# A change to a kernel

A Trainium2 kernel in raw Bass. Each change is traced through the code before it is run; then its result is given, and at the end why.

## The inputs

The reference program's inputs, by name, type and shape:

~~~text
x: float32 [16, 256, 128]
ctx_1024: float32 [16, 64, 128]
L0_xattn_Wq: float32 [128, 128]
L0_xattn_bq: float32 [128]
L0_xattn_Wk: float32 [128, 128]
L0_xattn_bk: float32 [128]
L0_xattn_Wv: float32 [128, 128]
L0_xattn_bv: float32 [128]
L0_xattn_Wo: float32 [128, 128]
L0_xattn_bo: float32 [128]
L0_ffn_Wr: float32 [128, 8]
L0_ffn_br: float32 [8]
L0_ffn_W1: float32 [8, 128, 512]
L0_ffn_b1: float32 [8, 512]
L0_ffn_W2: float32 [8, 512, 128]
L0_ffn_b2: float32 [8, 128]
~~~

## The kernel

This version passes the check below. Parts that the changes do not touch are left out, as marked.

~~~python
import numpy as np
import concourse.bass as bass
from concourse import mybir
from contextlib import ExitStack
F32 = mybir.dt.float32
F32R = mybir.dt.float32r
U32 = mybir.dt.uint32
ALU = mybir.AluOpType
ACT = mybir.ActivationFunctionType
AX_X = mybir.AxisListType.X
P = 128
HEADS = 16
SLOTS = 4
EPS = 1e-5
_WIDTHS = [("ident", P), ("wq_t", P), ("wk_t", P), ("wr", 8), ("bq_col", 1), ("bk_col", 1), ("head_mask", SLOTS),
           ("half_mask", 2), ("max_rows", 2), ("v_fill", 32), ("wv_t", P), ("wo_t", P),
           ("bv_rep", P), ("bo_row", P), ("br_row", 8)]
COL = {}
_at = 0
for _name, _w in _WIDTHS:
    COL[_name] = (_at, _at + _w)
    _at += _w
CONST_W = _at
FIRST_W = COL["wv_t"][0]
def xattn_moe_kernel(nc, x, ctx_t, consts, experts, out):
    B, TOK, D = x.shape
    KEYS = ctx_t.shape[2]
    QT = TOK // P
    HD = D // HEADS
    FC = 4
    F = FC * P
    NE = experts.shape[0]
    HALF = P // 2
    GROUPS = 4
    PAIRS = HEADS // 2
    SCALE = 1.0 / float(np.sqrt(np.float32(HD)))
    assert D == P and QT == 2 and 2 * KEYS == P and HD == 8 and SLOTS == 4 and B == 16
    with ExitStack() as ctx:
        def sb(name, shape, dt=F32):
            return ctx.enter_context(nc.sbuf_tensor(name, shape, dt))
        def psum(name):
            return ctx.enter_context(nc.psum_tensor(name, [P, 2, TOK], F32))
        def sem(name):
            return ctx.enter_context(nc.semaphore(name))
        QB = 3
# ... lines 46 to 50 left out
        eps_sb = sb("eps_sb", [P, QT])
        zeros = sb("zeros", [P, TOK])
        table_in = sb("table_in", [P, QT])
        stats1 = sb("stats1", [P, 2, QT, 6])
# ... lines 55 to 60 left out
        mv2 = sb("mv2", [P, 2, QT, 2])
        rstd2 = sb("rstd2", [P, 2, QT, 1])
        ve2 = sb("ve2", [P, 2, QT, 1])
        xn1 = sb("xn1", [P, B, QT, D])
        xn1_t = sb("xn1_t", [P, TOK])
        q_parts = sb("q_parts", [P, 2, 2, TOK], F32R)
        q_stack = sb("q_stack", [P, QB, SLOTS, TOK], F32R)
        k_parts = sb("k_parts", [P, 2, B * KEYS], F32R)
        k_stack = sb("k_stack", [P, SLOTS, B * KEYS])
        k_all = sb("k_all", [P, SLOTS, B * KEYS], F32R)
        k_diag = sb("k_diag", [P, SLOTS, B, 2, KEYS], F32R)
        v_all = sb("v_all", [P, B, PAIRS, 2 * HD, 2])
        negmax = sb("negmax", [P, 2, QT, HEADS])
        negmax_t = sb("negmax_t", [HEADS, 2, TOK], F32R)
        probs_t = sb("probs_t", [P, PAIRS, TOK])
        heads_sb = sb("heads_sb", [P, 2, TOK])
        numer = sb("numer", [P, 2, TOK])
        denom = sb("denom", [P, 2, TOK])
        inv_sum = sb("inv_sum", [P, TOK])
        attn_t = sb("attn_t", [P, TOK])
        bo_all = sb("bo_all", [P, D])
        x_bo = sb("x_bo", [P, 2, QT, D])
        x1 = sb("x1", [P, 3, QT, D])
        x1_b2 = sb("x1_b2", [P, QT, D])
        xn2 = sb("xn2", [P, 2, QT, D])
        xn2_t = sb("xn2_t", [P, 2, TOK])
        tok_sum = sb("tok_sum", [P, 2])
        route = sb("route", [1, NE])
        route_top = sb("route_top", [1, 8])
        expert_id = sb("expert_id", [1, 2, 8], U32)
        EW = F + FC + F + D
        ew = sb("ew", [P, 2, EW])
        hid_t = sb("hid_t", [P, FC, TOK])
        y_sb = sb("y_sb", [P, 2, QT, D])
        bank_a, bank_b, bank_c, bank_d, bank_e, bank_f, bank_g, bank_q = [psum(f"bank_{k}") for k in "abcdefgq"]
        MAX_BANK = [bank_a, bank_b, bank_c, bank_d]
        SCORE_BANK = [bank_e, bank_f, bank_a, bank_b]
        UP_BANK = [bank_c, bank_d]
        def const(name):
            a, b = COL[name]
            return cst[:, a:b]
        def const_col(name, k):
            a = COL[name][0] + k
            return cst[:, a:a + 1]
        def b1_of(par, c):
            return ew[:, par, F + c:F + c + 1]
        def w2_of(par, c):
            return ew[:, par, F + FC + c * D:F + FC + (c + 1) * D]
        def b2_of(par):
            return ew[:, par, F + FC + F:EW]
        def flat(bank):
            return bank.rearrange("p a t -> p (a t)")
        XLOADS = [0, 1, 2, 4, 10, B]
        PIECE = 4
        CLOADS = [0, 4, 8, B]
        STATS_AT = {-3: (0,), -2: (1,), 0: (2, 3), 1: (4, 5), 2: (6, 7), **{t: (t + 5,) for t in range(3, B - 5)}}
        SCALE_AT = {-3: ((0, 1),), -2: ((1, 2),), 0: ((2, 3),), 1: ((3, 4),), 2: ((4, 6),), 3: ((6, 8),),
                    **{t: ((t + 4, t + 5),) for t in range(4, B - 4)}}
        XN_AT = {1: (3,), 2: (4,), 3: (5,), 4: (6, 7), **{t: (t + 3,) for t in range(5, B - 3)}}
        LATE = 1
        ENDING = 2
        V_AT = {1: 1, 2: 2, 3: 3}
        FILLERS = {1: 2, 2: 1, 3: 1, 4: 2}
        RAMP = 5
        def late(n):
            return n < LATE
        def ending(n):
            return n >= ENDING
        ON_DVE = 2
# ... lines 130 to 134 left out
        max_in = [sem(f"max_in{k}") for k in range(QB)]
# ... lines 136 to 148 left out
        st1_done = sem("st1_done")
        max_done = sem("max_done")
        qlo_done = sem("qlo_done")
        inv_done = sem("inv_done")
# ... lines 153 to 164 left out
        qhi_done = sem("qhi_done")
        maxt_done = sem("maxt_done")
        hid_done = sem("hid_done")
        exp_done = sem("exp_done")
        heads_out = sem("heads_out")
        xn2t_done = sem("xn2t_done")
        k_proj = sem("k_proj")
        v_proj = sem("v_proj")
        bv_proj = sem("bv_proj")
        tr1_done = sem("tr1_done")
        q_proj = sem("q_proj")
        smax_done = sem("smax_done")
        tmax_done = sem("tmax_done")
        s_done = sem("s_done")
        pv_done = sem("pv_done")
        o_proj = sem("o_proj")
        tr2_done = sem("tr2_done")
        logit_done = sem("logit_done")
        up_done = sem("up_done")
        down_done = sem("down_done")
        zeros_set = sem("zeros_set")
        half_set = sem("half_set")
        kzero_pool = sem("kzero_pool")
        nm1_done = sem("nm1_done")
        shift1_done = sem("shift1_done")
        kdiag_done = sem("kdiag_done")
        vfill_done = sem("vfill_done")
        ve1_done = sem("ve1_done")
        rstd1_done = sem("rstd1_done")
        ve2_done = sem("ve2_done")
        rstd2_done = sem("rstd2_done")
        xn2_done = sem("xn2_done")
        attn_done = sem("attn_done")
        xbo_done = sem("xbo_done")
        x1b2_done = sem("x1b2_done")
        STEPS = range(-3, B + 6)
        def maxt_bank(n):
            return bank_d if n < RAMP else bank_f
        def live(n):
            return 0 <= n < B
        KGROUPS = [(0, PIECE), (PIECE, 2 * PIECE), (2 * PIECE, B)]
        def k_bank(g):
            return flat(bank_f) if g == 2 else bank_g[:, 1, :]
        def k_cols(g):
            return slice(KGROUPS[g][0] * KEYS, KGROUPS[g][1] * KEYS)
        def v_bank(c):
            return bank_g[:, c // 3, :]
        def cols_of(c):
            return slice(c * PIECE * KEYS, (c + 1) * PIECE * KEYS)
        block = ctx.enter_context(nc.Block())
        @block.sync
        def _(sp):
            def load_x(k):
                a, b = XLOADS[k], XLOADS[k + 1]
                sp.dma_start(x_sb[:, a:b], x[a:b].rearrange("b (p q) d -> p b q d", q=QT)).then_inc(x_in[k], 16)
# ... lines 220 to 223 left out
            def stack_k(g):
                cols = k_cols(g)
                if g == 0:
                    sp.wait_ge(kzero_dve, 1)
                else:
                    sp.wait_ge(kzero_pool, 1)
                sp.wait_ge(khi_done, g + 1)
                for row in range(2):
                    sp.dma_start(k_stack[row::4, :, cols], k_parts[:, 0, cols].bitcast(F32)
                                 ).then_inc(kstack_in[g], 16)
                sp.wait_ge(klo_done, g + 1)
                sp.dma_start(k_stack[2::4, :, cols], k_parts[:, 1, cols].bitcast(F32)).then_inc(kstack_in[g], 16)
            def stack_q_high(n):
                buf = n % QB
                sp.wait_ge(qhi_done, n + 1)
                if n <= 1:
                    sp.wait_ge(qzero_done, n + 1)
                if n == 2:
                    sp.wait_ge(qzero_pool, 1)
                if n >= QB:
                    sp.wait_ge(s_done, GROUPS * (n - QB + 1))
                for row in (0, 2):
                    sp.dma_start(q_stack[row::4, buf].bitcast(F32), q_parts[:, n % 2, 0, :].bitcast(F32)
                                 ).then_inc(qstack_in[buf], 16)
            def stack_q_low(n):
                buf = n % QB
                sp.wait_ge(qlo_done, n + 1)
                sp.dma_start(q_stack[1::4, buf].bitcast(F32), q_parts[:, n % 2, 1, :].bitcast(F32)
                             ).then_inc(qstack_in[buf], 16)
            def stack_max(n):
                buf = n % QB
                sp.wait_ge(maxt_done, n + 1)
                if n >= QB:
                    sp.wait_ge(s_done, GROUPS * (n - QB + 1))
                sp.dma_start(q_stack[3::32, buf].bitcast(F32), negmax_t[:, n % 2, :].bitcast(F32)
                             ).then_inc(max_in[buf], 16)
            def split_heads(n):
                sp.wait_ge(heads_out, n + 1)
                if n >= 2:
                    sp.wait_ge(inv_done, n - 1)
                sp.dma_start(denom[:, n % 2], heads_sb[1::2]).then_inc(denom_in, 16)
                if n >= 2:
                    sp.wait_ge(attn_done, n - 1)
                sp.dma_start(numer[:, n % 2], heads_sb[0::2]).then_inc(numer_in, 16)
            def load_expert(n):
                par = n % 2
                sp.wait_ge(id_done, n + 1)
                if n >= 2:
                    sp.wait_ge(down_done, n - 1)
                    sp.wait_ge(x1b2_done, n - 1)
                e = sp.value_load(expert_id[0:1, par, 0:1], min_val=0, max_val=NE - 1)
                for a, b, landed in ((0, F + FC, up_in), (F + FC, EW, down_in)):
                    sp.dma_start(ew[:, par, a:b], experts[bass.ds(e, 1), :, a:b].rearrange("o p c -> p (o c)")
                                 ).then_inc(landed[par], 16)
            def store_y(n):
                par = n % 2
                sp.wait_ge(y_done, n + 1)
                sp.dma_start(out[n:n + 1].rearrange("b (p q) d -> p (b q d)", q=QT),
                             y_sb[:, par].rearrange("p q d -> p (q d)")).then_inc(y_out[par], 16)
            for t in STEPS:
                if live(t - 6):
                    store_y(t - 6)
                if live(t - 2):
                    split_heads(t - 2)
                if live(t + 1) and t < RAMP:
                    stack_q_high(t + 1)
                if live(t - 4) and not late(t - 4):
                    load_expert(t - 4)
                if live(t):
                    stack_max(t)
                if live(t + 1) and t >= RAMP:
                    stack_q_high(t + 1)
                if live(t + 1):
# ... lines 297 to 312 left out
        def _(pool):
# ... lines 314 to 318 left out
            def zero_q():
                nc.gpsimd.memset(q_stack[:, 2].bitcast(F32), 0.0).then_inc(qzero_pool, 1)
            def scale1(a, b):
                group = slice(a, b)
                def like(c):
                    return c[:].unsqueeze(1).unsqueeze(3).to_broadcast([P, b - a, QT, 1])
# ... lines 325 to 351 left out
            def diag_k(c, h):
                some = slice(PIECE * c, PIECE * (c + 1))
                pool.wait_ge(kstack_in[min(c, 2)], 16 * 3)
                nc.gpsimd.tensor_scalar(k_diag[:, :, some, h, :],
                                        k_stack[:, :, cols_of(c)].rearrange("p s (b k) -> p s b k", k=KEYS),
                                        const_col("half_mask", h), const_col("max_rows", h), ALU.mult, ALU.add
                                        ).then_inc(kdiag_done, 1)
            def fill_v(c):
                mine = v_all[:, PIECE * c:PIECE * (c + 1)].rearrange("p b c r k -> p (b c) (r k)")
                nc.gpsimd.tensor_copy(mine, const("v_fill").unsqueeze(1).to_broadcast([P, PIECE * PAIRS, 32])
                                      ).then_inc(vfill_done, 1)
            def add_bo(n):
                if n == 0:
                    pool.wait_ge(bo_done, 1)
                if n >= 2:
                    pool.wait_ge(x1_done, n - 1)
                nc.gpsimd.tensor_tensor(x_bo[:, n % 2], x_sb[:, n],
                                        bo_all[:].unsqueeze(1).to_broadcast([P, QT, D]), ALU.add
                                        ).then_inc(xbo_done, 1)
            def normalise_heads(n):
                pool.wait_ge(inv_done, n + 1)
                pool.wait_ge(numer_in, 16 * (n + 1))
                if n >= 1:
                    pool.wait_ge(o_proj, n)
                nc.gpsimd.tensor_tensor(attn_t[:], numer[:, n % 2], inv_sum[:], ALU.mult).then_inc(attn_done, 1)
            def add_b2(n):
                par = n % 2
                pool.wait_ge(down_in[par], 16 * (n // 2 + 1))
                if n >= 1:
                    pool.wait_ge(y_done, n)
                nc.gpsimd.tensor_tensor(x1_b2[:], x1[:, n % 3], b2_of(par).unsqueeze(1).to_broadcast([P, QT, D]),
                                        ALU.add).then_inc(x1b2_done, 1)
# ... lines 384 to 414 left out
        def _(act):
            act.dma_start(cst[:, 0:FIRST_W], consts[:, 0:FIRST_W]).then_inc(cst_in[0], 16)
            act.dma_start(cst[:, FIRST_W:], consts[:, FIRST_W:]).then_inc(cst_in[1], 16)
            for k in (1, 2):
                some = slice(CLOADS[k], CLOADS[k + 1])
                act.dma_start(ctx_sb[:, some], ctx_t[some].rearrange("b p k -> p b k")).then_inc(ctx_in[k], 16)
            act.wait_ge(half_set, 1)
            nc.scalar.activation(table_in[:], minus_half[:], ACT.Exp)
            def high_k(g):
                act.wait_ge(k_proj, g + 1)
                nc.scalar.activation(k_parts[:, 0, k_cols(g)], k_bank(g), ACT.Identity, bias=const("bk_col")
                                     ).then_inc(khi_done, 1)
            def place_k(c, slots):
                act.wait_ge(khi_done, min(c, 2) + 1)
                for m in slots:
                    nc.scalar.activation(k_all[:, m, cols_of(c)], k_parts[:, 0, cols_of(c)].bitcast(F32), ACT.Copy,
                                         scale=const_col("head_mask", m)).then_inc(kall_act, 1)
            def v_of(c):
                act.wait_ge(v_proj, c + 1)
                act.wait_ge(vfill_done, c + 1)
                for h in range(2):
                    rows = slice(HALF * h, HALF * (h + 1))
                    mine = v_all[rows, PIECE * c:PIECE * (c + 1)].rearrange("p b c r k -> p (b c) r k")
                    nc.scalar.copy(mine[:, :, HD * h:HD * (h + 1), 0],
                                   v_bank(c)[rows].rearrange("p (c d) -> p c d", d=HD)).then_inc(v_act, 1)
            def normalise_x(n):
                act.wait_ge(shift1_done, n + 1 - ON_DVE)
                for q in range(QT):
                    nc.scalar.activation(xn1[:, n, q, :], x_sb[:, n, q, :], ACT.Identity, bias=shift1[:, n, q, :],
                                         scale=rstd1[:, n, q, :]).then_inc(xn1_act, 1)
            def high_q(n):
                par = n % 2
                act.wait_ge(q_proj, n + 1)
                if n >= 2:
                    act.wait_ge(qstack_in[(n - 2) % QB], 48 * ((n - 2) // QB + 1))
                    act.wait_ge(smax_done, n - 1)
                nc.scalar.activation(q_parts[:, par, 0, :], bank_q[:, 1, :], ACT.Identity,
                                     bias=const("bq_col")).then_inc(qhi_done, 1)
            def exp_group(n, g):
                act.wait_ge(s_done, GROUPS * n + g + 1)
                if g == 0 and n >= 1:
                    act.wait_ge(pv_done, n)
                nc.scalar.activation(probs_t[:, 2 * g:2 * g + 2, :], SCORE_BANK[g][:], ACT.Exp,
                                     scale=SCALE).then_inc(exp_done, 1)
            def copy_heads(n):
                act.wait_ge(pv_done, n + 1)
                if n >= 1:
                    act.wait_ge(numer_in, 16 * n)
                    act.wait_ge(denom_in, 16 * n)
                nc.scalar.copy(heads_sb[:], bank_g[:]).then_inc(heads_out, 1)
            def xn2_transposed(n):
                par = n % 2
                act.wait_ge(tr2_done, n + 1)
                if n >= 2:
                    act.wait_ge(up_done, 2 * (n - 1))
                    act.wait_ge(logit_done, n - 1)
                nc.scalar.activation(xn2_t[:, par, :], bank_f[:, 0, :], ACT.Identity,
                                     accum_out=tok_sum[:, par:par + 1]).then_inc(xn2t_done, 1)
            def max_transposed(n):
                par = n % 2
                act.wait_ge(tmax_done, n + 1)
                if n >= 2:
                    act.wait_ge(max_in[(n - 2) % QB], 16 * ((n - 2) // QB + 1))
                nc.scalar.copy(negmax_t[:, par, :], maxt_bank(n)[0:HEADS, 0, :]).then_inc(maxt_done, 1)
            def xn1_transposed(n):
                act.wait_ge(tr1_done, n + 1)
                if n >= 1:
                    act.wait_ge(q_proj, n)
                nc.scalar.copy(xn1_t[:], bank_e[:, 0, :]).then_inc(xn1t_done, 1)
            def relu(n, half):
                par = n % 2
                if half == 0:
                    act.wait_ge(up_in[par], 16 * (n // 2 + 1))
                    if n >= 1:
                        act.wait_ge(down_done, n)
                for c in (2 * half, 2 * half + 1):
                    act.wait_ge(up_done, 2 * n + half + 1)
                    nc.scalar.activation(hid_t[:, c, :], UP_BANK[half][:, c % 2, :], ACT.Relu,
                                         bias=b1_of(par, c)).then_inc(hid_done, 1)
            for t in STEPS:
# ... lines 495 to 499 left out
                if live(t - 2):
                    copy_heads(t - 2)
                if live(t + 1) and t < RAMP:
                    xn1_transposed(t + 1)
                    high_q(t + 1)
                if t == 0:
                    high_k(1)
                if live(t - 4) and late(t - 4):
                    xn2_transposed(t - 4)
                if live(t - 1):
                    exp_group(t - 1, 0)
                    exp_group(t - 1, 1)
                if live(t) and t < RAMP:
                    max_transposed(t)
                if live(t - 1):
                    exp_group(t - 1, 2)
                    exp_group(t - 1, 3)
                if t == 0:
                    v_of(0)
                    normalise_x(2)
                    high_k(2)
                    place_k(1, range(SLOTS))
                if t in V_AT:
                    v_of(V_AT[t])
                if live(t + 1) and t >= RAMP:
                    high_q(t + 1)
                if live(t - 5):
                    relu(t - 5, 0)
                    if live(t):
                        max_transposed(t)
                    relu(t - 5, 1)
                for n in XN_AT.get(t, ()):
                    normalise_x(n)
                if live(t + 2) and t >= RAMP - 1:
                    xn1_transposed(t + 2)
                if t in (5, 6):
                    place_k(2, (2 * t - 10, 2 * t - 9))
                if t in (7, 8):
                    place_k(3, (2 * t - 14, 2 * t - 13))
                if live(t - 3) and ending(t - 3):
                    xn2_transposed(t - 3)
        @block.tensor
        def _(pe):
            ident = const("ident")
            def keep_busy(bank, times):
                for _ in range(times):
                    nc.tensor.matmul(bank[:, 1, :], zeros[:, 0:P], zeros[:], start=True, stop=True)
            pe.wait_ge(zeros_set, 1)
            keep_busy(bank_f, 4)
            pe.wait_ge(cst_in[0], 16)
            def project_k(g):
                pe.wait_ge(ctx_in[g], 16)
                if g == 1:
                    pe.wait_ge(klo_done, 1)
                if g == 2:
                    pe.wait_ge(bo_done, 1)
                nc.tensor.matmul(k_bank(g), const("wk_t"), ctx_sb[:, KGROUPS[g][0]:KGROUPS[g][1]],
                                 start=True, stop=True).then_inc(k_proj, 1)
            def project_v(c):
                if c == 0:
                    pe.wait_ge(cst_in[1], 16)
                    pe.wait_ge(klo_done, 2)
                if c == 1:
                    pe.wait_ge(klo_done, 2)
                    pe.wait_ge(v_act, 2)
                if c >= 2:
                    pe.wait_ge(heads_out, c - 1)
                if c == 3:
                    pe.wait_ge(x1_done, 1)
                for k in range(PIECE):
                    for h in range(2):
                        mm = nc.tensor.matmul(v_bank(c)[HALF * h:HALF * (h + 1), k * HALF:(k + 1) * HALF],
                                              ctx_sb[:, PIECE * c + k, :], const("wv_t")[:, HALF * h:HALF * (h + 1)],
                                              start=True, stop=True, tile_position=(0, HALF * h))
                mm.then_inc(v_proj, 1)
            def project_bv():
                pe.wait_ge(cst_in[1], 16)
                nc.tensor.matmul(bank_f[:, 0, 0:P], const("bv_rep"), const("wo_t"), start=True, stop=True
                                 ).then_inc(bv_proj, 1)
            def scores_for_max(n):
                par = n % 2
                pe.wait_ge(qhi_done, n + 1)
                pe.wait_ge(kall_dve, 1)
                pe.wait_ge(kall_act, 4 * (n // PIECE) + 1)
                if n >= 1:
                    pe.wait_ge(max_done, 4 * n)
                if 1 <= n <= RAMP:
                    pe.wait_ge(maxt_done, n)
                if n >= 2:
                    pe.wait_ge(exp_done, GROUPS * (n - 1))
                if n >= 6:
                    pe.wait_ge(hid_done, 4 * (n - 5))
                for q in range(QT):
                    for tile in range(4):
                        rows = slice(32 * tile, 32 * (tile + 1))
                        mm = nc.tensor.matmul(MAX_BANK[tile][:, q, :], q_parts[rows, par, 0, q * P:(q + 1) * P],
                                              k_all[rows, :, n * KEYS:(n + 1) * KEYS], start=True, stop=True,
                                              tile_position=(32 * tile, 0))
                mm.then_inc(smax_done, 1)
            def heads_product(n):
                if live(n - 4):
                    pe.wait_ge(y_done, n - 3)
                elif live(n - 2):
                    pe.wait_ge(x1_done, n - 1)
                if n >= 1:
# ... lines 605 to 607 left out
                if n in (1, 2):
                    pe.wait_ge(v_act, 4 + 2 * n)
                pe.wait_ge(exp_done, GROUPS * (n + 1))
                for c in range(PAIRS):
                    tile, a = c % 4, c // 4
                    mm = nc.tensor.matmul(bank_g[32 * tile:32 * (tile + 1), a, :],
                                          v_all[:, n, c].rearrange("p r k -> p (r k)"), probs_t[:, c, :],
                                          start=True, stop=True, tile_position=(0, 32 * tile))
                mm.then_inc(pv_done, 1)
            def logits(n):
                par = n % 2
                pe.wait_ge(xn2t_done, n + 1)
                if late(n) and n + 4 < RAMP:
                    pe.wait_ge(qlo_done, n + 6)
                elif live(n + 4):
                    pe.wait_ge(qlo_done, n + 5)
                if n >= 1:
                    pe.wait_ge(route_done, n)
                nc.tensor.matmul(bank_q[0:1, 0, 0:NE], tok_sum[:, par:par + 1], const("wr"),
                                 start=True, stop=True).then_inc(logit_done, 1)
            def scores_t(n):
                buf = n % QB
                pe.wait_ge(qstack_in[buf], 48 * (n // QB + 1))
                pe.wait_ge(max_in[buf], 16 * (n // QB + 1))
                if n < 3 * PIECE:
                    pe.wait_ge(kdiag_done, 2 * (n // PIECE + 1))
                else:
                    pe.wait_ge(kdiag_done, 8)
                if n == 0:
                    pe.wait_ge(klo_done, 3)
                pe.wait_ge(xn1t_done, min(n + 3, B))
                for shalf in range(2):
                    if shalf == 0 and n >= 3:
                        pe.wait_ge(xn2t_done, n - 2)
                    if shalf == 1 and live(n + 1):
                        pe.wait_ge(max_done, 4 * (n + 1) + 2)
                    for low in range(2):
                        for i in range(2):
                            rows = slice(HALF * i, HALF * (i + 1))
                            slot = 2 * shalf + low
                            mm = nc.tensor.matmul(SCORE_BANK[2 * shalf + i][:, low, :],
                                                  k_diag[rows, slot, n].rearrange("p h k -> p (h k)"),
                                                  q_stack[rows, buf, slot, :], start=True, stop=True)
                            if low == 1:
                                mm.then_inc(s_done, 1)
            def project_o(n):
                pe.wait_ge(attn_done, n + 1)
                if live(n + 1):
                    pe.wait_ge(heads_out, n + 2)
                elif live(n - 3):
                    pe.wait_ge(y_done, n - 2)
                for q in range(QT):
                    mm = nc.tensor.matmul(bank_g[:, 0, q * P:(q + 1) * P], attn_t[:, q * P:(q + 1) * P],
                                          const("wo_t"), start=True, stop=True)
                mm.then_inc(o_proj, 1)
            def project_q(n):
                pe.wait_ge(xn1t_done, n + 1)
                if n >= 1:
                    pe.wait_ge(qlo_done, n)
                if n <= RAMP:
                    if live(n - 6):
                        pe.wait_ge(route_done, n - 5)
                elif live(n - 5):
                    pe.wait_ge(route_done, n - 4)
                nc.tensor.matmul(bank_q[:, 1, :], const("wq_t"), xn1_t[:], start=True, stop=True
                                 ).then_inc(q_proj, 1)
            def transpose_max(n):
                par = n % 2
                pe.wait_ge(max_done, 4 * (n + 1))
                if n >= RAMP:
                    pe.wait_ge(exp_done, GROUPS * (n - 1) + 2)
                for q in range(QT):
                    mm = nc.tensor.transpose(maxt_bank(n)[0:HEADS, 0, q * P:(q + 1) * P], negmax[:, par, q, :], ident)
                mm.then_inc(tmax_done, 1)
            def up(n, half):
                par = n % 2
                if half == 0:
                    pe.wait_ge(up_in[par], 16 * (n // 2 + 1))
                if live(n + 5):
                    pe.wait_ge(max_done, 4 * (n + 5) + 3 + half)
                elif n >= 1:
                    pe.wait_ge(hid_done, 4 * (n - 1) + 2 * half + 2)
                for c in (2 * half, 2 * half + 1):
                    mm = nc.tensor.matmul(UP_BANK[half][:, c % 2, :], ew[:, par, c * P:(c + 1) * P],
                                          xn2_t[:, par, :], start=True, stop=True)
                mm.then_inc(up_done, 1)
            def transpose1(n):
                if n < ON_DVE:
                    pe.wait_ge(xn1_dve, QT * (n + 1))
                else:
                    pe.wait_ge(xn1_act, QT * (n + 1 - ON_DVE))
                if live(n - 3):
                    pe.wait_ge(exp_done, GROUPS * (n - 3) + 1)
                if n >= 1:
                    pe.wait_ge(xn1t_done, n)
                for q in range(QT):
                    mm = nc.tensor.transpose(bank_e[:, 0, q * P:(q + 1) * P], xn1[:, n, q, :], ident)
                mm.then_inc(tr1_done, 1)
            def down(n, half):
                par = n % 2
                if half == 0:
                    pe.wait_ge(down_in[par], 16 * (n // 2 + 1))
                    if live(n + 2):
                        pe.wait_ge(x1_done, n + 3)
                    elif n >= 1:
                        pe.wait_ge(y_done, n)
                pe.wait_ge(hid_done, 4 * n + 2 * half + 2)
                for c in (2 * half, 2 * half + 1):
                    for q in range(QT):
                        mm = nc.tensor.matmul(bank_g[:, 0, q * P:(q + 1) * P], hid_t[:, c, q * P:(q + 1) * P],
                                              w2_of(par, c), start=(c == 0 and q == 0), stop=(c == FC - 1),
                                              skip_group_check=True)
                if half == 1:
                    mm.then_inc(down_done, 1)
            def transpose2(n):
                par = n % 2
                pe.wait_ge(xn2_done, QT * (n + 1))
                if live(n + 3) and n + 3 >= RAMP:
                    pe.wait_ge(maxt_done, n + 4)
                elif live(n + 2):
                    pe.wait_ge(exp_done, GROUPS * (n + 2) + 2)
                else:
                    pe.wait_ge(xn2t_done, n)
                for q in range(QT):
                    mm = nc.tensor.transpose(bank_f[:, 0, q * P:(q + 1) * P], xn2[:, par, q, :], ident)
                mm.then_inc(tr2_done, 1)
            for t in STEPS:
                if t == -2:
                    project_k(0)
                    keep_busy(bank_f, 2)
                if live(t):
                    scores_for_max(t)
# ... lines 740 to 743 left out
                if t == 0:
                    keep_busy(bank_e, 1)
                if live(t + 1) and t < RAMP:
                    transpose1(t + 1)
                    if 2 <= t < RAMP - 1:
                        keep_busy(bank_f, 1)
                    project_q(t + 1)
                if t == -1:
                    project_bv()
                if t == 0:
                    project_k(1)
                if t == 3:
                    project_o(0)
                if live(t - 4) and late(t - 4):
                    transpose2(t - 4)
                if live(t - 4) and not late(t - 4):
                    logits(t - 4)
                if live(t - 1):
                    scores_t(t - 1)
                if t == 0:
                    keep_busy(bank_e, 2)
                if live(t) and t < RAMP:
                    transpose_max(t)
                if t == 0:
                    project_v(0)
                    project_k(2)
                if t in V_AT:
                    project_v(V_AT[t])
                if live(t - 3) and t > 3:
                    project_o(t - 3)
                if t in FILLERS:
                    keep_busy(bank_c, FILLERS[t])
                if live(t - 4) and late(t - 4):
                    logits(t - 4)
                if live(t + 1) and t >= RAMP:
                    project_q(t + 1)
                if live(t - 5):
                    up(t - 5, 0)
                    if live(t):
                        transpose_max(t)
                    up(t - 5, 1)
                if live(t + 2) and t >= RAMP - 1:
                    transpose1(t + 2)
                if live(t - 5):
                    down(t - 5, 0)
                    down(t - 5, 1)
                if live(t - 3) and ending(t - 3):
                    transpose2(t - 3)
        @block.vector
        def _(dve):
            nc.vector.memset(k_stack[:, :, 0:4 * KEYS], 0.0).then_inc(kzero_dve, 1)
            nc.vector.memset(q_stack[:, 0].bitcast(F32), 0.0).then_inc(qzero_done, 1)
            def low_k(g):
                dve.wait_ge(khi_done, g + 1)
                nc.vector.scalar_tensor_tensor(
                    out=k_parts[:, 1, k_cols(g)], in0=k_bank(g), scalar=const("bk_col"),
                    in1=k_parts[:, 0, k_cols(g)].bitcast(F32), op0=ALU.add, op1=ALU.subtract).then_inc(klo_done, 1)
            def place_k():
                dve.wait_ge(khi_done, 1)
                for m in range(3):
                    st = nc.vector.tensor_scalar(k_all[:, m, cols_of(0)], k_parts[:, 0, cols_of(0)].bitcast(F32),
                                                 const_col("head_mask", m), None, ALU.mult)
                st.then_inc(kall_dve, 1)
            def add_bias_rows():
                dve.wait_ge(bv_proj, 1)
                nc.vector.tensor_tensor(bo_all[:], bank_f[:, 0, 0:P], const("bo_row"), ALU.add).then_inc(bo_done, 1)
            def normalise_x(n):
                dve.wait_ge(rstd1_done, n + 1)
                for q in range(QT):
                    nc.vector.tensor_scalar(xn1[:, n, q, :], x_sb[:, n, q, :], mv1[:, n, q, 0:1],
                                            rstd1[:, n, q, :], ALU.subtract, ALU.mult).then_inc(xn1_dve, 1)
            def add_y(n):
                par = n % 2
                dve.wait_ge(down_done, n + 1)
                dve.wait_ge(x1b2_done, n + 1)
                if n >= 2:
                    dve.wait_ge(y_out[par], 16 * (n // 2))
                nc.vector.tensor_tensor(y_sb[:, par], bank_g[:, 0, :].rearrange("p (q d) -> p q d", q=QT),
                                        x1_b2[:], ALU.add).then_inc(y_done, 1)
            def reduce_max(n, tiles):
                par = n % 2
                if tiles[0] == 0:
                    dve.wait_ge(smax_done, n + 1)
                    if n >= 2:
                        dve.wait_ge(tmax_done, n - 1)
                for tile in tiles:
                    nc.vector.tensor_reduce(negmax[:, par, :, SLOTS * tile:SLOTS * (tile + 1)],
                                            MAX_BANK[tile][:].rearrange("p q (s k) -> p q s k", k=KEYS),
                                            AX_X, ALU.max, negate=True).then_inc(max_done, 1)
            def route_logits(n):
                dve.wait_ge(logit_done, n + 1)
                if n >= 1:
                    dve.wait_ge(id_done, n)
                nc.vector.scalar_tensor_tensor(out=route[:], in0=bank_q[0:1, 0, 0:NE], scalar=1.0 / TOK,
                                               in1=const("br_row")[0:1], op0=ALU.mult, op1=ALU.add
                                               ).then_inc(route_done, 1)
            def route_best(n):
                dve.wait_ge(route_done, n + 1)
                nc.vector.max(route_top[:], route[:]).then_inc(top_done, 1)
                dve.wait_ge(top_done, n + 1)
                if n >= 2:
                    dve.wait_ge(up_in[n % 2], 16 * (n // 2))
                nc.vector.max_index(expert_id[:, n % 2, :], route_top[:], route[:]).then_inc(id_done, 1)
            def add_x1(n):
                par = n % 2
                dve.wait_ge(o_proj, n + 1)
                dve.wait_ge(xbo_done, n + 1)
                if n >= 3:
                    dve.wait_ge(x1b2_done, n - 2)
                nc.vector.tensor_tensor(x1[:, n % 3], bank_g[:, 0, :].rearrange("p (q d) -> p q d", q=QT),
                                        x_bo[:, par], ALU.add).then_inc(x1_done, 1)
            def stats2_of(n):
                par = n % 2
                dve.wait_ge(x1_done, n + 1)
                for q in range(QT):
                    st = nc.vector.bn_stats(stats2[:, par, q, :], x1[:, n % 3, q, :])
                st.then_inc(st2_raw, 1)
                dve.wait_ge(st2_raw, n + 1)
                if n >= 2:
                    dve.wait_ge(xn2_done, QT * (n - 1))
                for q in range(QT):
                    st = nc.vector.bn_aggr(mv2[:, par, q, :], stats2[:, par, q, :])
                st.then_inc(st2_done, 1)
            def stats1_of(n):
                par = n % 2
                for k, first in enumerate(XLOADS[:-1]):
                    if n == first:
                        dve.wait_ge(x_in[k], 16)
                for q in range(QT):
                    st = nc.vector.bn_stats(stats1[:, par, q, :], x_sb[:, n, q, :])
                st.then_inc(st1_raw, 1)
                dve.wait_ge(st1_raw, n + 1)
                for q in range(QT):
                    st = nc.vector.bn_aggr(mv1[:, n, q, :], stats1[:, par, q, :])
                st.then_inc(st1_done, 1)
            def low_q(n):
                par = n % 2
                dve.wait_ge(qhi_done, n + 1)
                if n >= 2:
                    dve.wait_ge(qstack_in[(n - 2) % QB], 48 * ((n - 2) // QB + 1))
                nc.vector.scalar_tensor_tensor(
                    out=q_parts[:, par, 1, :], in0=bank_q[:, 1, :], scalar=const("bq_col"),
                    in1=q_parts[:, par, 0, :].bitcast(F32), op0=ALU.add, op1=ALU.subtract
                ).then_inc(qlo_done, 1)
            def invert_sums(n):
                dve.wait_ge(denom_in, 16 * (n + 1))
                if n >= 1:
                    dve.wait_ge(attn_done, n)
                nc.vector.reciprocal(inv_sum[:], denom[:, n % 2]).then_inc(inv_done, 1)
            for t in STEPS:
                if t == -2:
                    normalise_x(0)
                    dve.wait_ge(cst_in[0], 16)
                    place_k()
                if t == -1:
                    low_k(0)
                    normalise_x(1)
                if live(t - 6):
                    add_y(t - 6)
                if live(t):
                    reduce_max(t, (0, 1))
                if live(t - 4) and not late(t - 4):
                    route_logits(t - 4)
                if t == 1:
                    low_k(2)
                if live(t):
                    reduce_max(t, (2, 3))
                if live(t - 4) and not late(t - 4):
                    route_best(t - 4)
                if live(t + 1) and 0 <= t < RAMP:
                    low_q(t + 1)
                if t == 0:
                    low_k(1)
                    nc.vector.memset(q_stack[:, 1].bitcast(F32), 0.0).then_inc(qzero_done, 1)
                if live(t - 3):
                    add_x1(t - 3)
                    stats2_of(t - 3)
                if live(t - 4) and late(t - 4):
                    route_logits(t - 4)
                    route_best(t - 4)
                if live(t + 1) and t >= RAMP:
                    low_q(t + 1)
                for n in STATS_AT.get(t, ()):
                    stats1_of(n)
                if t == -1:
                    low_q(0)
                    dve.wait_ge(cst_in[1], 16)
                    add_bias_rows()
                if live(t - 2):
                    invert_sums(t - 2)
_ARGS = ["x", "ctx_t", "consts", "experts"]
def kernel(**inputs):
# ... lines 936 to 939 left out
    B, TOK, D = x.shape
    KEYS = ctx.shape[1]
    W1, W2 = a["L0_ffn_W1"], a["L0_ffn_W2"]
    NE, _, F = W1.shape
    HD = D // HEADS
    f32 = np.float32
    feature = np.arange(D).reshape(2, 2, SLOTS, HD)
    rows_of = feature.transpose(0, 1, 3, 2).reshape(D)
    by_slot = feature.reshape(2, 2, 2, 2, HD)
# ... lines 949 to 975 left out
    ], axis=2)
# ... lines 977 to 979 left out
    for name in _ARGS:
        v = np.ascontiguousarray(arrays[name])
        in_map[f"in_{name}"] = v
        args.append(nc.dram_tensor(f"in_{name}", v.shape, mybir.dt.from_np(v.dtype), kind="ExternalInput").ap())
    args.append(nc.dram_tensor("out_y", x.shape, F32, kind="ExternalOutput").ap())
# ... lines 985 to 988 left out
~~~

## The check

Each version is built for the chip and then run in the instruction-level simulator with its race detector on. The run must end, and the outputs must be finite and agree with the reference within bounds. A version can fail by a data race, a semaphore race, a deadlock, NaN or inf, wrong values, a read of memory that it has not written, or a refusal by the build. The simulator fills memory that was never written with NaN and refuses most reads of bytes that still belong to an earlier tile.

## Change 1, to the kernel above

~~~diff
--- before.py
+++ after.py
@@ -70,8 +70,8 @@
         k_all = sb("k_all", [P, SLOTS, B * KEYS], F32R)
         k_diag = sb("k_diag", [P, SLOTS, B, 2, KEYS], F32R)
         v_all = sb("v_all", [P, B, PAIRS, 2 * HD, 2])
-        negmax = sb("negmax", [P, 2, QT, HEADS])
-        negmax_t = sb("negmax_t", [HEADS, 2, TOK], F32R)
+        negmax = sb("negmax", [P, 2, HEADS, QT])
+        negmax_t = sb("negmax_t", [2 * HEADS, 2, P])
         probs_t = sb("probs_t", [P, PAIRS, TOK])
         heads_sb = sb("heads_sb", [P, 2, TOK])
         numer = sb("numer", [P, 2, TOK])
@@ -174,7 +174,6 @@
         tr1_done = sem("tr1_done")
         q_proj = sem("q_proj")
         smax_done = sem("smax_done")
-        tmax_done = sem("tmax_done")
         s_done = sem("s_done")
         pv_done = sem("pv_done")
         o_proj = sem("o_proj")
@@ -198,8 +197,6 @@
         xbo_done = sem("xbo_done")
         x1b2_done = sem("x1b2_done")
         STEPS = range(-3, B + 6)
-        def maxt_bank(n):
-            return bank_d if n < RAMP else bank_f
         def live(n):
             return 0 <= n < B
         KGROUPS = [(0, PIECE), (PIECE, 2 * PIECE), (2 * PIECE, B)]
@@ -255,8 +252,8 @@
                 sp.wait_ge(maxt_done, n + 1)
                 if n >= QB:
                     sp.wait_ge(s_done, GROUPS * (n - QB + 1))
-                sp.dma_start(q_stack[3::32, buf].bitcast(F32), negmax_t[:, n % 2, :].bitcast(F32)
-                             ).then_inc(max_in[buf], 16)
+                sp.dma_start(q_stack[3::32, buf].rearrange("p s (q t) -> p (s q) t", q=QT).bitcast(F32),
+                             negmax_t[:, n % 2, :]).then_inc(max_in[buf], 16)
             def split_heads(n):
                 sp.wait_ge(heads_out, n + 1)
                 if n >= 2:
@@ -470,12 +467,6 @@
                     act.wait_ge(logit_done, n - 1)
                 nc.scalar.activation(xn2_t[:, par, :], bank_f[:, 0, :], ACT.Identity,
                                      accum_out=tok_sum[:, par:par + 1]).then_inc(xn2t_done, 1)
-            def max_transposed(n):
-                par = n % 2
-                act.wait_ge(tmax_done, n + 1)
-                if n >= 2:
-                    act.wait_ge(max_in[(n - 2) % QB], 16 * ((n - 2) // QB + 1))
-                nc.scalar.copy(negmax_t[:, par, :], maxt_bank(n)[0:HEADS, 0, :]).then_inc(maxt_done, 1)
             def xn1_transposed(n):
                 act.wait_ge(tr1_done, n + 1)
                 if n >= 1:
@@ -509,8 +500,6 @@
                 if live(t - 1):
                     exp_group(t - 1, 0)
                     exp_group(t - 1, 1)
-                if live(t) and t < RAMP:
-                    max_transposed(t)
                 if live(t - 1):
                     exp_group(t - 1, 2)
                     exp_group(t - 1, 3)
@@ -525,8 +514,6 @@
                     high_q(t + 1)
                 if live(t - 5):
                     relu(t - 5, 0)
-                    if live(t):
-                        max_transposed(t)
                     relu(t - 5, 1)
                 for n in XN_AT.get(t, ()):
                     normalise_x(n)
@@ -583,8 +570,6 @@
                 pe.wait_ge(kall_act, 4 * (n // PIECE) + 1)
                 if n >= 1:
                     pe.wait_ge(max_done, 4 * n)
-                if 1 <= n <= RAMP:
-                    pe.wait_ge(maxt_done, n)
                 if n >= 2:
                     pe.wait_ge(exp_done, GROUPS * (n - 1))
                 if n >= 6:
@@ -671,14 +656,6 @@
                     pe.wait_ge(route_done, n - 4)
                 nc.tensor.matmul(bank_q[:, 1, :], const("wq_t"), xn1_t[:], start=True, stop=True
                                  ).then_inc(q_proj, 1)
-            def transpose_max(n):
-                par = n % 2
-                pe.wait_ge(max_done, 4 * (n + 1))
-                if n >= RAMP:
-                    pe.wait_ge(exp_done, GROUPS * (n - 1) + 2)
-                for q in range(QT):
-                    mm = nc.tensor.transpose(maxt_bank(n)[0:HEADS, 0, q * P:(q + 1) * P], negmax[:, par, q, :], ident)
-                mm.then_inc(tmax_done, 1)
             def up(n, half):
                 par = n % 2
                 if half == 0:
@@ -722,9 +699,7 @@
             def transpose2(n):
                 par = n % 2
                 pe.wait_ge(xn2_done, QT * (n + 1))
-                if live(n + 3) and n + 3 >= RAMP:
-                    pe.wait_ge(maxt_done, n + 4)
-                elif live(n + 2):
+                if live(n + 2):
                     pe.wait_ge(exp_done, GROUPS * (n + 2) + 2)
                 else:
                     pe.wait_ge(xn2t_done, n)
@@ -762,8 +737,6 @@
                     scores_t(t - 1)
                 if t == 0:
                     keep_busy(bank_e, 2)
-                if live(t) and t < RAMP:
-                    transpose_max(t)
                 if t == 0:
                     project_v(0)
                     project_k(2)
@@ -772,6 +745,7 @@
                 if live(t - 3) and t > 3:
                     project_o(t - 3)
                 if t in FILLERS:
+                    pe.wait_ge(max_done, 4 * t + 3)
                     keep_busy(bank_c, FILLERS[t])
                 if live(t - 4) and late(t - 4):
                     logits(t - 4)
@@ -779,8 +753,6 @@
                     project_q(t + 1)
                 if live(t - 5):
                     up(t - 5, 0)
-                    if live(t):
-                        transpose_max(t)
                     up(t - 5, 1)
                 if live(t + 2) and t >= RAMP - 1:
                     transpose1(t + 2)
@@ -825,11 +797,20 @@
                 if tiles[0] == 0:
                     dve.wait_ge(smax_done, n + 1)
                     if n >= 2:
-                        dve.wait_ge(tmax_done, n - 1)
+                        dve.wait_ge(maxt_done, n - 1)
                 for tile in tiles:
-                    nc.vector.tensor_reduce(negmax[:, par, :, SLOTS * tile:SLOTS * (tile + 1)],
+                    nc.vector.tensor_reduce(negmax[:, par, SLOTS * tile:SLOTS * (tile + 1)].rearrange("p s q -> p q s"),
                                             MAX_BANK[tile][:].rearrange("p q (s k) -> p q s k", k=KEYS),
                                             AX_X, ALU.max, negate=True).then_inc(max_done, 1)
+            def transpose_max(n):
+                par = n % 2
+                dve.wait_ge(max_done, 4 * (n + 1))
+                if n >= 2:
+                    dve.wait_ge(max_in[(n - 2) % QB], 16 * ((n - 2) // QB + 1))
+                for b in range(P // 32):
+                    rows = slice(32 * b, 32 * (b + 1))
+                    tr = nc.vector.transpose(negmax_t[:, par, rows], negmax[rows, par].rearrange("p h q -> p (h q)"))
+                tr.then_inc(maxt_done, 1)
             def route_logits(n):
                 dve.wait_ge(logit_done, n + 1)
                 if n >= 1:
@@ -910,6 +891,8 @@
                     reduce_max(t, (2, 3))
                 if live(t - 4) and not late(t - 4):
                     route_best(t - 4)
+                if live(t):
+                    transpose_max(t)
                 if live(t + 1) and 0 <= t < RAMP:
                     low_q(t + 1)
                 if t == 0:
~~~

### Trace

1. The diff in order.
   - `negmax` becomes `[P, 2, HEADS, QT]`. `negmax_t` becomes `[32, 2, 128]`, plain F32.
   - `tmax_done` and `maxt_bank` go.
   - `stack_max` views its destination as `p (s q) t`.
   - ACT loses `max_transposed` and its two calls.
   - `scores_for_max` loses its `maxt_done` wait.
   - PE loses `transpose_max` and both calls.
   - `transpose2` loses its `maxt_done` branch.
   - `keep_busy(bank_c, ...)` gains a `max_done` wait.
   - `reduce_max` waits on `maxt_done` and writes a permuted view.
   - DVE gains `transpose_max(n)`: four 32x32 transposes after `reduce_max(t, (2, 3))` and `route_best`, before `low_q`.

2. Reduce shapes. Bank tile `[P, 2, 256]` becomes `p q s k` with KEYS=64, so `[128, 2, 4, 64]` reduces to `[128, 2, 4]`. The output `negmax[:, par, 4*tile:4*tile+4]` is `[128, 4, 2]`, permuted to `[128, 2, 4]`. Head 4*tile+s, half q lands at column 2*(4*tile+s)+q. Four tiles fill all 32 columns, so nothing unwritten is read.

3. Does the transpose put values where the DMA expects them? Block b reads `negmax[32b:32b+32, par]` as `[32, 32]` and writes `negmax_t[:, par, 32b:32b+32]`, also `[32, 32]`. Row 2h+q, column p then holds head h, token q*128+p. Four blocks fill 128 columns. The Trainium skill says the Vector transpose works in 32x32 blocks, which is why it is split so. Each instruction has one SBUF input, so the two-input quadrant hazard is absent. Input starts at quadrant b and output at quadrant 0; the skill's account of held instructions treats input and output quadrants separately.

4. DMA order. The destination `q_stack[3::32, buf]` is `[4, 4, 256]`, viewed as `[4, 8, 128]`; s has step 256 and q step 128, so they merge. Its flat row is (tile*4+s)*2+q = 2h+q, matching the source `[32, 128]`. Both sides hold 4096 elements, and token q*128+t sits at column q*128+t. The layout closes.

5. Number format. Formerly ACT wrote `negmax_t` as F32R; now raw F32 bits reach the F32R `q_stack` through `bitcast(F32)` on the destination. Could the values drift? The shift for a head and token is the same for every key, so any rounding of it multiplies numerator and denominator alike and cancels in `numer * inv_sum`. Both sides of the DMA are F32, so no cast is requested of the SP queue.

6. Reads after writes on DVE. `dve.wait_ge(max_done, 4 * (n + 1))` precedes the transposes: 4 at n=0, 8 at n=1, 64 at n=15. `maxt_done` rises on the fourth transpose only. Vector is strict FIFO, and SP waits `maxt_done >= n+1` before its DMA.

7. Buffer reuse. `reduce_max(2)` overwrites `negmax` par 0 after `maxt_done >= 1`, transpose 0. `transpose_max(2)` overwrites `negmax_t` par 0 after `max_in[0] >= 16`, DMA 0. n=5 waits `max_in[0] >= 32`, DMA 3; n=15 waits `max_in[1] >= 80`, DMA 13. Could another increment meet it? The next DMA on that semaphore is n+1, which needs `maxt_done >= n+2`, later in the same DVE stream. No.

8. Deadlock at the new wait? At DVE step t it needs `stack_max(t-2)`, SP step t-2. Ahead of it there, `store_y(t-8)` needs DVE's step t-2 `add_y`; `load_expert(t-6)` needs `id_done` from `route_best` at DVE step t-2, placed before that step's transpose. Its own `s_done` wait is for `scores_t(t-5)`, PE step t-4. For t=3, SP needs `stack_max(1)` behind `stack_q_high(2)`, whose `qhi_done` 3 follows `project_q(2)` at PE step 1. All point backward.

9. bank_d. PE no longer transposes into it, so the lost `maxt_done` wait in `scores_for_max` guarded nothing else there: DVE's reads close with `max_done >= 4n`. Banks a and b, read by exp, close with `exp_done >= 4(n-1)` from n=2, and no exp exists before `scores_for_max(1)`. Later relu reads of c and d close with `hid_done`.

10. bank_c fillers. The removed PE transpose had supplied the wait for bank_c's reduce. The fill at t=1 now waits `max_done >= 7`: four from n=0, then tiles 0, 1, 2, where tile 2 is bank_c. At t=4 it is 19. Can it hang at t=1? DVE does reduces 0 and 1, then `low_k(2)`, needing `khi_done` 3 from ACT's step 0 after `project_k(2)` at PE step 0. It proceeds.

11. bank_f in `transpose2`. n=2 runs at the end of step 5 and waits `exp_done >= 18`, group 1 of batch 4, the last exp to read bank_f. The previous `xn2_transposed(1)` read closes through `scores_t(4)`, waiting `xn2t_done >= 2`. For n=12 the wait is 58, batch 14 group 1, with `scores_t(14)` having waited `xn2t_done >= 12`. n=13 waits 62. n=14 takes `xn2t_done >= 14`, and `xn2_transposed(13)` follows batch 15's exps on ACT. For n=0 at step 4 the wait is 10, ACT step 3. The call for n=1 is in omitted lines; its exact place cannot be checked.

12. Did other PE work lean on the removed `max_done` wait? `scores_t` second half waits `4(n+1)+2` for banks a and b. `up(n, 0)` waits `4(n+5)+3` and `up(n, 1)` waits `+4` for c and d; with n=11 on, `hid_done` serves and all 64 reduces were covered at n=10. `project_k(2)` writes bank_f after `bo_done`, with `scores_t(0)` held by `klo_done` 3. `keep_busy(bank_f, 1)` at t=2, 3 follows `exp_done >= 4(t-1)` in `scores_for_max`. `keep_busy(bank_e, 2)` follows `project_q(1)`, which waited `xn1t_done >= 2`. `transpose1` has its own exp wait.

13. Did ACT lean on `tmax_done`? `exp_group`, `relu`, `high_q` and `xn2_transposed` each wait on their own producer and consumer. No printed use of `tmax_done` remains. `heads_product` is partly left out; its printed bank_g waits do not use the removed semaphores.

14. Weighing. No fault appears in the printed lines. The riskiest new access is the transposes' write of `negmax_t[:, par]` against the DMA of batch n-2, closed by `dve.wait_ge(max_in[(n - 2) % QB], ...)`; next is the bank_c filler, closed by `max_done, 4 * t + 3`. Remaining doubt lies in the build's view of the F32 source and in the omitted lines. The forecast is that the version passes.

Verdict before the run: it passes the check (chance of passing: 85 in 100).

### Result

The version passed the check. It also gave the right result on a Trainium2 chip.

## Why change 1 passed

A near version failed with a data race:

~~~text
PsumBankConflict: PSUM bank conflict (core 0): PE WRITE(bank_c) and the earlier DVE READ(bank_c) both use PSUM bank 2, partitions 0-31, and nothing orders them: the earlier instruction is DVE instruction #43 and engine PE is only synchronized with DVE instructions through #42.
Prior Instruction I-3069 : DVE TensorReduce out=[dt.float32@negmax_set+48:[[64, 128], [1, 2], [2, 4]]] in=[dt.float32@bank_c_set:[[512, 128], [64, 8], [1, 64]]] op=AluOpType.max axis=AxisListType.X negate=True  update:S[max_done]++1
[cut]
~~~

From that version to this one:

~~~diff
--- before.py
+++ after.py
@@ -746,4 +746,5 @@
                     project_o(t - 3)
                 if t in FILLERS:
+                    pe.wait_ge(max_done, 4 * t + 3)
                     keep_busy(bank_c, FILLERS[t])
                 if live(t - 4) and late(t - 4):
~~~

The easiest place to break was the filler `keep_busy(bank_c, FILLERS[t])`. It writes the bank that `reduce_max` reads for tile 2. In the kernel before the change, PE's own `transpose_max(t)` waited `max_done >= 4 * (n + 1)` ahead of the filler in the same step. The change moves that transpose to DVE, so the wait leaves PE. The new line `pe.wait_ge(max_done, 4 * t + 3)` replaces it: 7 at t=1, 19 at t=4, in each case the tile 2 reduce.

The near version lacks only that line. Its message names a PE write to bank_c against a DVE TensorReduce writing `negmax_set+48`. With 32 elements per parity and 8 per tile, 48 is parity 1, tile 2. That is likely n=1. PE's last waits on DVE before that filler include `max_done` 6 and `klo_done` 3 in `scores_t(0)`. `low_k(2)` stands directly before the tile 2 reduce, which fits "only synchronized with DVE instructions through #42".

The rule is on the PSUM skill page: two engines must not access one bank and quadrant at once. The message applies it as a required ordering. The near version on a chip: not run.

The trace in hindsight. The forecast was right. Step 10 decided it: it found that the removed PE transpose "had supplied the wait for bank_c's reduce" and recounted 7 and 19. Step 12 covered some of the other PE work that could have leaned on the same wait.

Step 14 left the build's view of the F32 source open; the pass settles that it is accepted and the values agree. Step 11 left the call of `transpose2(1)` to omitted lines, and step 13 `heads_product`. The simulator's pass shows no race reported there, and the chip run gave the right result, but neither shows the omitted code.

To carry over. When an instruction moves off PE together with its semaphore wait, list each later PE write into a PSUM bank that the wait had covered, dummy matmuls included. For each, check that a remaining count reaches the last reader of that bank.
